# A change to a kernel

A Trainium2 kernel in Tile for eight cores. Each change is traced through the code before it is run; then its result is given, and at the end why.

## The inputs

From the reference program:

~~~python
kernel_name = 'mk_seq_postln_d2_jaxref_r8_c0657c'
~~~

The reference program's inputs, by name, type and shape, before any split over the cores:

~~~text
L0_attn_x: bfloat16 [4, 512, 256]
L0_attn_Wq: bfloat16 [256, 2048]
L0_attn_Wkv: bfloat16 [256, 1024]
L0_attn_Wo: bfloat16 [2048, 256]
L0_ffn_SU_ug: bfloat16 [256]
L0_ffn_SU_dp: bfloat16 [1024]
L0_ffn_Wscale_ug: bfloat16 [2048]
L0_ffn_Wscale_dp: bfloat16 [256]
L0_ffn_W_up: bfloat16 [1024, 256]
L0_ffn_W_gate: bfloat16 [1024, 256]
L0_ffn_W_down: bfloat16 [256, 1024]
L1_attn_w_attn: bfloat16 [256, 768]
L1_attn_w_proj: bfloat16 [256, 256]
L1_ffn_w_gate: bfloat16 [256, 8]
L1_ffn_w_gate_up: bfloat16 [8, 256, 256]
L1_ffn_w_down: bfloat16 [8, 128, 256]
L1_ffn_w_sh_gate_up: bfloat16 [256, 1024]
L1_ffn_w_sh_down: bfloat16 [512, 256]
~~~

## The kernel

This version passes the check below.

~~~python
from contextlib import ExitStack, nullcontext
import numpy as np
import ml_dtypes
import concourse.bass as bass
import concourse.tile as tile
from concourse import mybir
from concourse.kernels.custom_comms.operand import DstId, remote_transfer
from concourse.kernels.custom_comms.mesh import tile_mesh_allgather_device
from concourse.libnrt import (
    TRN2_NUM_CORES_PER_NODE,
    PhysicalAddress,
    get_dma_mask_from_physical,
    logical_to_physical_core_id,
)
F32 = mybir.dt.float32
BF16 = mybir.dt.bfloat16
AF = mybir.ActivationFunctionType
ALU = mybir.AluOpType
LOW, HIGH = 1e-15, 1e15
CHIP = [list(range(8))]
EIGHT = ("core_a", "core_b", "hbm")
def input_shard_spec():
    return {
        "L0_attn_x": (("core_a", "core_b"), None, None),
        "L0_ffn_W_up": (EIGHT, None),
        "L0_ffn_W_gate": (EIGHT, None),
        "L0_ffn_W_down": (EIGHT, None),
        "L0_ffn_Wscale_dp": (EIGHT,),
    }
NODE = TRN2_NUM_CORES_PER_NODE
def _pair_plan(node_id_4):
    phys = [logical_to_physical_core_id(lg, node_id_4, trn_type="TRN2") for lg in range(NODE)]
    plan = {}
    for lg, ps in enumerate(phys):
        pd = phys[lg ^ 1]
        free = get_dma_mask_from_physical(ps, pd)
        engines = [e for e in range(16) if free >> e & 1][:8]
        assert len(engines) == 8
        plan[ps] = (pd, sum(1 << e for e in engines))
    return plan
def _hadamard(n):
    h = np.ones((1, 1), np.float32)
    while h.shape[0] < n:
        h = np.block([[h, h], [h, -h]])
    return h
def _constants():
    eye = np.eye(128, dtype=np.float32)
    had = _hadamard(128)
    rot = np.zeros((128, 128), np.float32)
    for m in range(128):
        if m % 64 < 32:
            rot[m + 32, m] = -1.0
        else:
            rot[m - 32, m] = 1.0
    mats = np.concatenate([eye, rot, had, -had], axis=1)
    inv = 1.0 / 10000.0 ** (np.arange(0, 64, 2, dtype=np.float32) / np.float32(64))
    ang = np.arange(512, dtype=np.float32)[:, None] * inv[None, :].astype(np.float32)
    cos = np.concatenate([np.cos(ang)] * 4, axis=1).T
    sin = np.concatenate([np.sin(ang)] * 4, axis=1).T
    tab = np.zeros((2, 128, 2, 4, 2, 64), np.float32)
    for j in range(2):
        for o in range(2):
            for n, t in enumerate((cos, sin)):
                tab[j, :, n, :, o, :] = t[:, (j ^ o)::2].reshape(128, 4, 64)
    tab = tab.reshape(2, 128, 1024)
    i = np.arange(256)[:, None]
    k = np.arange(256)[None, :]
    full = np.zeros((2, 256, 4, 2, 64), bool)
    for j in range(2):
        full[j, :, :, 0] = (k <= i).reshape(256, 4, 64)
        full[j, :, :, 1] = ((k <= i) if j else (k < i)).reshape(256, 4, 64)
    full = full.reshape(2, 256, 512)
    hidden = 1.0 - full[:, 0:64, 0:128].astype(np.float32)
    p = np.arange(128)
    tri = [hidden[:, p % 64, :]] + [hidden[:, 32 * h + p % 32, :] for h in range(2)]
    eye64 = -1e30 * np.eye(64, dtype=np.float32)
    neg = [eye64[p % 64]] + [eye64[32 * h + p % 32] for h in range(2)]
    neg = np.broadcast_to(np.concatenate(neg, axis=1), (2, 128, 192))
    add = np.where(full, 0.0, -1e38).reshape(2, 2, 128, 512).transpose(0, 2, 1, 3)
    bf = ml_dtypes.bfloat16
    small = np.concatenate([tab] + tri + [neg], axis=2)
    return mats.astype(bf), small.astype(bf), np.ascontiguousarray(add).reshape(2, 128, 1024).astype(bf)
def kernel(tc, ins, outs):
    nc = tc.nc
    out = outs[0]
    V, S, G, T = nc.vector, nc.scalar, nc.gpsimd, nc.tensor
    pid = nc.partition_id()
    par = pid % 2
    other = (pid // 2) * 2 + 1 - par
    mats_np, small_np, add_np = _constants()
    mats_d = nc.inline_tensor(mats_np, name="c_mats")
    small_d = nc.inline_tensor(small_np, name="c_small")
    add_d = nc.inline_tensor(add_np, name="c_add")
    with (
        tc.tile_pool(name="const", bufs=1) as cp,
        tc.tile_pool(name="act", bufs=1) as ap,
        tc.tile_pool(name="work", bufs=2) as wp,
        tc.tile_pool(name="ps_s", bufs=2, space=bass.MemoryType.PSUM) as ps_s,
        tc.tile_pool(name="ps_a", bufs=2, space=bass.MemoryType.PSUM) as ps_a,
        tc.tile_pool(name="ps_b", bufs=2, space=bass.MemoryType.PSUM) as ps_b,
    ):
        banks = {"a": [ps_a], "b": [ps_b], "ab": [ps_a, ps_b]}
        stream = ["a", 0]
        def glued(first):
            return nullcontext() if first else tc.high_priority(offset=1000)
        def on(name):
            stream[0] = name
        stage = tc.tile_pool(name="stage", bufs=1)
        sp_ = stage.__enter__()
        def mtile(shape, dt=F32, name="mt"):
            pools = banks[stream[0]]
            stream[1] += 1
            return pools[stream[1] % len(pools)].tile(shape, dt, tag="m", name=name)
        def otile(shape, name="ot"):
            return mtile(shape, F32, name)
        def stile(shape, name="st"):
            full = ps_s.tile([128, 1024], F32, tag="s", name=name)
            return full[:, 0:512].rearrange("p (u n) -> p u n", u=2)
        zt = cp.tile([128, 512], BF16, name="zt")
        V.memset(zt[:], 0.0)
        warm = ps_s.tile([128, 1024], F32, tag="s", name="warm")
        for _ in range(8):
            T.matmul(warm[:, 0:512], zt[:, 0:128], zt[:], start=True, stop=True)
        mats = cp.tile([128, 512], BF16, name="mats")
        xall = cp.tile([128, 2, 2, 256], BF16, name="xall")
        xv = ins["L0_attn_x"][0].rearrange("(t p j) d -> p t j d", p=128, j=2)
        wkv = cp.tile([128, 2, 1024], BF16, name="wkv")
        wqr = sp_.tile([128, 2, 2048], BF16, name="wqr")
        wq = cp.tile([128, 2, 4, 4, 2, 64], BF16, name="wq")
        small = cp.tile([128, 1600], BF16, name="small")
        wkv_v = ins["L0_attn_Wkv"].rearrange("(k p) n -> p k n", p=128)
        wq_v = ins["L0_attn_Wq"].rearrange("(k p) n -> p k n", p=128)
        ld = nc.scalar.dma_start
        ld2 = nc.sync.dma_start
        ld(out=mats[:, 0:256], in_=mats_d[:, 0:256])
        ld(out=wqr[:, :, 0:512], in_=wq_v[:, :, 0:512])
        ld(out=wkv[:, :, 0:256], in_=wkv_v[:, :, 0:256])
        def ld_x(t):
            for o in range(2):
                src = bass.ds(1 - par, 1) if o else bass.ds(par, 1)
                ld2(out=xall[:, o, t], in_=xv[:, t, src, :].rearrange("p j d -> p (j d)"))
        ld_x(0)
        ld2(out=small[:], in_=small_d[bass.ds(par, 1)].rearrange("j p n -> p (j n)"))
        ld2(out=wqr[:, :, 512:1024], in_=wq_v[:, :, 512:1024])
        ld2(out=wkv[:, :, 512:1024], in_=wkv_v[:, :, 512:1024])
        ld2(out=wkv[:, :, 256:512], in_=wkv_v[:, :, 256:512])
        for b in range(2, 4):
            ld2(out=wqr[:, :, 512 * b:512 * b + 512], in_=wq_v[:, :, 512 * b:512 * b + 512])
        ld2(out=mats[:, 256:512], in_=mats_d[:, 256:512])
        ld_x(1)
        tab = small[:, 0:1024].rearrange("p (c n) -> p c n", c=2)
        tri = small[:, 1024:1408].rearrange("p (v n) -> p v n", v=3)
        neg = small[:, 1408:1600].rearrange("p (v n) -> p v n", v=3)
        ident = mats[:, 0:128]
        rotm = mats[:, 128:256]
        had = mats[:, 256:384]
        nhad = mats[:, 384:512]
        wo = cp.tile([128, 16, 256], BF16, name="wo")
        wo_v = ins["L0_attn_Wo"].rearrange("(k p) n -> p k n", p=128)
        for b in range(2):
            ld2(out=wo[:, 8 * b:8 * b + 8], in_=wo_v[:, 8 * b:8 * b + 8])
        wud = cp.tile([128, 2, 256], BF16, name="wud")
        ld2(out=wud[:, 0], in_=ins["L0_ffn_W_up"][:, :])
        ld2(out=wud[:, 1], in_=ins["L0_ffn_W_gate"][:, :])
        wdn = cp.tile([32, 1024], BF16, name="wdn")
        ld2(out=wdn[:], in_=ins["L0_ffn_W_down"][:, :])
        sc_ug = cp.tile([128, 2], BF16, name="sc_ug")
        ld2(out=sc_ug[:], in_=ins["L0_ffn_Wscale_ug"].rearrange("(u c p) -> p u c", u=2, p=128)[:, :, bass.ds(pid, 1)].rearrange("p u c -> p (u c)"))
        sc_dp = cp.tile([32, 1], BF16, name="sc_dp")
        ld2(out=sc_dp[:], in_=ins["L0_ffn_Wscale_dp"].rearrange("(p u) -> p u", u=1))
        su_ug = cp.tile([128, 2], BF16, name="su_ug")
        ld2(out=su_ug[:], in_=ins["L0_ffn_SU_ug"].rearrange("(k p) -> p k", p=128))
        su_dp = cp.tile([128, 8], BF16, name="su_dp")
        ld2(out=su_dp[:], in_=ins["L0_ffn_SU_dp"].rearrange("(k p) -> p k", p=128))
        wa = cp.tile([128, 2, 768], BF16, name="wa")
        ld2(out=wa[:], in_=ins["L1_attn_w_attn"].rearrange("(k p) n -> p k n", p=128))
        wpj = cp.tile([128, 2, 256], BF16, name="wpj")
        ld2(out=wpj[:], in_=ins["L1_attn_w_proj"].rearrange("(k p) n -> p k n", p=128))
        wr = cp.tile([128, 2, 8], BF16, name="wr")
        ld2(out=wr[:], in_=ins["L1_ffn_w_gate"].rearrange("(k p) n -> p k n", p=128))
        wgu = cp.tile([128, 2, 8, 256], BF16, name="wgu")
        for k in range(2):
            ld2(out=wgu[:, k], in_=ins["L1_ffn_w_gate_up"][:, 128 * k:128 * k + 128, :].rearrange("e p n -> p e n"))
        wsg = cp.tile([128, 2, 1024], BF16, name="wsg")
        ld2(out=wsg[:], in_=ins["L1_ffn_w_sh_gate_up"].rearrange("(k p) n -> p k n", p=128))
        wd = cp.tile([128, 12, 256], BF16, name="wd")
        ld2(out=wd[:, 0:8], in_=ins["L1_ffn_w_down"].rearrange("e p n -> p e n"))
        ld2(out=wd[:, 8:12], in_=ins["L1_ffn_w_sh_down"].rearrange("(k p) n -> p k n", p=128))
        mhalf = cp.tile([128, 1], F32, name="mhalf")
        V.memset(mhalf[:], -0.5)
        ones = cp.tile([128, 1], F32, name="ones")
        V.memset(ones[:], 1.0)
        onesb = cp.tile([128, 1], BF16, name="onesb")
        V.memset(onesb[:], 1.0)
        PW = (256, 512)
        Pt = []
        for t in range(2):
            Pt.append([])
            for k in range(2):
                p_ = cp.tile([128, 8, PW[t]], BF16, name=f"P{t}{k}")
                z = PW[t] - 128
                G.memset(p_[:, :, z:z + 64], 0.0)
                Pt[t].append(p_)
        v0 = cp.tile([128, 4, 8, 65], BF16, name="v0")
        G.memset(v0[:, :, :, 64:65], 1.0)
        v1 = cp.tile([128, 4, 16, 17], BF16, name="v1")
        G.memset(v1[:, :, :, 16:17], 1.0)
        wkp = cp.tile([128, 2, 16, 32], BF16, name="wkp")
        wqp = cp.tile([128, 2, 16, 32], BF16, name="wqp")
        xT = ap.tile([128, 2, 4, 2, 64], BF16, name="xT")
        kr = ap.tile([128, 4, 512], BF16, name="kr")
        qr = ap.tile([128, 4, 4, 256], BF16, name="qr")
        rec = ap.tile([128, 96], F32, name="rec")
        rec0 = rec[:, 0:64].rearrange("p (t h) -> p t h", t=2)
        rec1 = rec[:, 64:96].rearrange("p (t h) -> p t h", t=2)
        oT = ap.tile([128, 2, 16, 128], BF16, name="oT")
        xb = [ap.tile([128, 2, 256], BF16, name=f"xb{n}") for n in range(4)]
        xl = [ap.tile([128, 2, 256], BF16, name=f"xl{n}") for n in range(2)]
        x1T = ap.tile([128, 2, 2, 128], BF16, name="x1T")
        x2s = ap.tile([128, 2, 2, 128], BF16, name="x2s")
        x3T = ap.tile([128, 2, 2, 128], BF16, name="x3T")
        x2g = [ap.tile([128, 256], BF16, name=f"x2g{t}") for t in range(2)]
        fin = [ap.tile([128, 8, 256], BF16, name=f"fin{t}") for t in range(2)]
        flags = ap.tile([128, 8, 2], BF16, name="flags")
        xo = ap.tile([128, 2, 256], BF16, name="xo")
        aT = ap.tile([128, 2, 8, 128], BF16, name="aT")
        actm = ap.tile([128, 2, 12, 128], BF16, name="actm")
        cmb = ap.tile([128, 2, 8], F32, name="cmb")
        q1 = ap.tile([128, 4, 256], BF16, name="q1")
        k1 = ap.tile([128, 4, 512], BF16, name="k1")
        o1 = ap.tile([128, 2, 256], BF16, name="o1")
        o1T = ap.tile([128, 2, 2, 128], BF16, name="o1T")
        def x_trans(t):
            for o in range(2):
                pt = mtile([128, 2, 128], BF16, "xTp")
                for k in range(2):
                    T.transpose(pt[:, k], xall[:, o, t, 128 * k:128 * k + 128], ident)
                V.tensor_copy(xT[:, :, 2 * t:2 * t + 2, o, :], pt[:].rearrange("p k (a n) -> p k a n", a=2))
        def rope(parts):
            raws, rots = [], []
            for (dst, src_ps, cos, sin, view, eng) in parts:
                raw = wp.tile([128, 512], BF16, tag="raw", name="raw")
                with tc.high_priority(offset=200):
                    S.copy(raw[:], src_ps[:])
                raws.append(raw)
                a = wp.tile([128, 512], BF16, tag="ra", name="ra")
                eng.tensor_tensor(view(a[:]), view(raw[:]), cos, ALU.mult)
                rots.append(a)
            for n, (dst, src_ps, cos, sin, view, eng) in enumerate(parts):
                rp = mtile([128, 512], F32, "rp")
                turned = T.matmul(rp[:], rotm, raws[n][:], start=True, stop=True)
                b_ = wp.tile([128, 512], BF16, tag="rb", name="rb")
                V.tensor_tensor(view(b_[:]), view(rp[:]), sin, ALU.mult)
                V.tensor_tensor(dst, view(rots[n][:]), view(b_[:]), ALU.add)
            return turned
        def k_part(t, b2, eng=None):
            kp = mtile([128, 512], F32, "kp")
            for bb in range(2):
                b = 2 * b2 + bb
                for k in range(2):
                    T.matmul(kp[:, 256 * bb:256 * bb + 256], wkv[:, k, 128 * b:128 * b + 128], xT[:, k, 2 * t:2 * t + 2].rearrange("p a o n -> p (a o n)"), start=k == 0, stop=k == 1)
            cs = [tab[:, c, 256 * t:256 * t + 256].unsqueeze(1).broadcast_to([128, 2, 256]) for c in range(2)]
            return (kr[:, 2 * b2:2 * b2 + 2, 256 * t:256 * t + 256], kp, cs[0], cs[1], lambda u: u.rearrange("p (b n) -> p b n", b=2), eng or V)
        def k_proj(t, b2):
            rope([k_part(t, b2)])
        def v_proj(a):
            vp = mtile([128, 512], F32, "vp")
            for k in range(2):
                T.matmul(vp[:], xT[:, k, a].rearrange("p o n -> p (o n)"), wkv[:, k, 512:1024], start=k == 0, stop=k == 1)
            S.copy(v0[:, a, :, 0:64], vp[:].rearrange("p (h d) -> p h d", h=8))
        def wq_order(b, eng):
            for k in range(2):
                eng.tensor_copy(wq[:, k, b].rearrange("p i r d -> p r i d"), wqr[:, k, 512 * b:512 * b + 512].rearrange("p (r i d) -> p r i d", r=2, i=4))
        tq = tab.rearrange("p c (a o n) -> p c a o n", a=4, o=2)[:, :, :, 0, :]
        def q_part(t, b, eng=None):
            qp = mtile([128, 512], F32, "qp")
            for i in range(4):
                for k in range(2):
                    T.matmul(qp[:, 128 * i:128 * i + 128], wq[:, k, b, i].rearrange("p r d -> p (r d)"), xT[:, k, 2 * t:2 * t + 2, 0, :], start=k == 0, stop=k == 1)
            cs = [tq[:, c, 2 * t:2 * t + 2, :].unsqueeze(1).broadcast_to([128, 4, 2, 64]) for c in range(2)]
            return (qr[:, b, :, 128 * t:128 * t + 128].rearrange("p i (a n) -> p i a n", a=2), qp, cs[0], cs[1], lambda u: u.rearrange("p (i a n) -> p i a n", i=4, a=2), eng or V)
        def q_proj(t, b):
            return rope([q_part(t, b)])
        UNITS = {0: [(0, 0, 128, 0, True), (1, 192, 64, 64, True)],
                 1: [(0, 0, 128, 128, False), (1, 128, 128, 128, False), (2, 256, 128, 128, True), (3, 448, 64, 192, True)]}
        def p_blocks(P, h, t):
            return [(a, P[:, h, 128 * a:128 * a + 128]) for a in range(2 if t == 0 else 4)]
        def score_units(P, t, mms, scale, variants, pos_of, units=None):
            for (a, off, w, q0, masked) in UNITS[t] if units is None else [UNITS[t][u] for u in units]:
                sp = ps_s.tile([128, 1024], F32, tag="s", name="sp")[:].rearrange("p (r n) -> p r n", r=2)
                so = [sp[:, r, 0:4 * w].rearrange("p (i n) -> p i n", i=4) for r in range(2)]
                if t and len(variants) == 2:
                    T.matmul(sp[:, 0, :], zt[:, 0:128], zt[:], start=True, stop=True)
                todo = [mms(r, a, slice(q0, q0 + w)) for r in range(2)]
                for n in range(len(todo[0])):
                    for r in range(2):
                        isl, kk, qq, pos = todo[r][n]
                        with glued(n + r == 0):
                            T.matmul(so[r][:, isl], kk, qq, start=n == 0, stop=not masked and n == len(todo[0]) - 1, tile_position=pos)
                if masked:
                    for v in variants:
                        for r in range(2):
                            p0 = pos_of(r)
                            rows = 64 if len(variants) == 1 else 32
                            with glued(False):
                              T.matmul(so[r][:, :, 0:64], tri[p0:p0 + rows, v], neg[p0:p0 + rows, v].unsqueeze(1).broadcast_to([rows, 4, 64]), start=False, stop=v == variants[-1], tile_position=(p0, 0))
                S.activation(P[:, :, off:off + w].rearrange("p (r i) n -> p r i n", r=2), sp[:, :, 0:4 * w].rearrange("p r (i n) -> p r i n", i=4), AF.Exp, scale=scale)
        osbs = {}
        def norm0(t, b, r, op):
            if r == 0:
                osbs[t, b] = wp.tile([128, 512], BF16, tag="osb", name="osb")
            osb = osbs[t, b]
            c0 = 8 * b + 4 * r
            V.reciprocal(rec0[:, t, c0:c0 + 4], op[:, :, 64])
            V.tensor_tensor(
                osb[:, 256 * r:256 * r + 256].rearrange("p (h d) -> p h d", h=4), op[:, :, 0:64],
                rec0[:, t, c0:c0 + 4].unsqueeze(2).broadcast_to([128, 4, 64]), ALU.mult)
        def attn0(t, b):
            P = Pt[t][b % 2]
            def mms(r, a, qs):
                h = slice(64 * r, 64 * r + 64)
                return [(slice(0, 4), kr[h, b, 128 * a:128 * a + 128], qr[h, b, :, qs], (64 * r, 0))]
            score_units(P, t, mms, 0.125, [0], lambda r: 64 * r)
        def av0(t, b):
            P = Pt[t][b % 2]
            for r in range(2):
                op = otile([128, 4, 65], "op")
                for i in range(4):
                    blks = p_blocks(P, 4 * r + i, t)
                    for n, (a, l) in enumerate(blks):
                        with glued(i + n == 0):
                            T.matmul(op[:, i], l, v0[:, a, 2 * b + r, :], start=n == 0, stop=n == len(blks) - 1)
                norm0(t, b, r, op)
        def o_trans(t, b):
            tp = mtile([128, 4, 128], BF16, "otp")
            for c in range(4):
                with glued(c == 0):
                    T.transpose(tp[:, c], osbs[t, b][:, 128 * c:128 * c + 128], ident)
            S.copy(oT[:, t, 4 * b:4 * b + 4, :], tp[:])
        def residual(ps, res, low=None):
            T.matmul(ps[:], ident, res, start=True, stop=False)
            if low is not None:
                T.matmul(ps[:], ident, low, start=False, stop=False)
        def layernorm(yy, dst, low=None):
            st = wp.tile([128, 6], F32, tag="st", name="st")
            mv = wp.tile([128, 2], F32, tag="mv", name="mv")
            rs = wp.tile([128, 1], F32, tag="rs", name="rs")
            V.bn_stats(st[:], yy)
            V.bn_aggr(mv[:], st[:])
            V.tensor_scalar(rs[:], mv[:, 1:2], 1e-5, None, ALU.add)
            G.tensor_tensor(rs[:], rs[:], mhalf[:], ALU.pow)
            V.tensor_scalar(dst, yy, mv[:, 0:1], rs[:, 0:1], ALU.subtract, ALU.mult)
            if low is not None:
                full = wp.tile([128, 256], F32, tag="full", name="full")
                V.tensor_scalar(full[:], yy, mv[:, 0:1], rs[:, 0:1], ALU.subtract, ALU.mult)
                G.tensor_tensor(low, full[:], dst, ALU.subtract)
        def to_T(src, dst, rhs=None, n=0):
            raw = mtile([128, 256], F32, "tT")
            for _ in range(n):
                T.matmul(raw[:], zt[:, 0:128], rhs, start=True, stop=True)
            pt = raw[:].bitcast(BF16)[:, 0:256].rearrange("p (k n) -> p k n", k=2)
            for k in range(2):
                T.transpose(pt[:, k], src[:, 128 * k:128 * k + 128], ident)
            V.tensor_copy(dst, pt)
        def wo_ln(t):
            aps = mtile([128, 256], F32, "aps")
            residual(aps, xall[:, 0, t])
            for c in range(16):
                T.matmul(aps[:], oT[:, t, c], wo[:, c], start=False, stop=c == 15)
            layernorm(aps[:], xb[0][:, t], xl[0][:, t])
            to_T(xb[0][:, t], x1T[:, t], oT[:, t, 14:16], 8 if t else 0)
        def glu(dst, gu):
            th = wp.tile([128, 256], F32, tag="th", name="th")
            S.activation(th[:], gu[:, 0], AF.Tanh, scale=0.5)
            m = wp.tile([128, 256], BF16, tag="gm", name="gm")
            V.scalar_tensor_tensor(m[:], th[:], 1.0, gu[:, 0], ALU.add, ALU.mult)
            V.scalar_tensor_tensor(dst, m[:], 0.5, gu[:, 1], ALU.mult, ALU.mult)
        def ffn0(t, gw):
            for c2 in range(4):
                gu = otile([128, 2, 256], "gu")
                for u in range(2):
                    for cc in range(2):
                        c = 2 * c2 + cc
                        for k in range(2):
                            w0 = 256 * k + 128 * (1 - u)
                            T.matmul(gu[:, u, 128 * cc:128 * cc + 128], gw[:, c, w0:w0 + 128], x1T[:, t, k], start=k == 0, stop=k == 1)
                glu(aT[:, t, 2 * c2:2 * c2 + 2].rearrange("p c n -> p (c n)"), gu)
            dn = mtile([128, 256], F32, "dn")
            residual(dn, xb[0][:, t], xl[0][:, t])
            for c in range(8):
                T.matmul(dn[:], aT[:, t, c], gw[:, :, 512 + 32 * c:512 + 32 * c + 32], start=False, stop=c == 7)
            layernorm(dn[:], xb[1][:, t], xl[1][:, t])
            to_T(xb[1][:, t], x2s[:, t], aT[:, t, 6:8], 8 if t else 0)
        plans = [_pair_plan(0), _pair_plan(1)]
        def exchange(t, cc, sem):
            for arm in tc.SwitchCoreId([mybir.EngineType.Pool], n=NODE if plans[0] == plans[1] else 4 * NODE):
                dst, engines = plans[arm.node_id_4 & 1][arm.pa.phys]
                pa = PhysicalAddress.from_phys(dst)
                cc.remote_dma_fused([remote_transfer(
                    dst_ids=[DstId(rid=pa.rid, pnc=pa.pnc)], dma_engine_mask=engines, remote_sem=sem.sem,
                    src=x2s[:, t].rearrange("p k n -> p (k n)"), dst=x2g[t][:])])
            cc.wait_inc(sem, 8, acquire=[x2g[t][:]])
        def q_one(t):
            qp = mtile([128, 4, 128], F32, "q1p")
            for g in range(4):
                for k in range(2):
                    T.matmul(qp[:, g], wqp[:, k, 4 * g:4 * g + 4, :].rearrange("p h d -> p (h d)"), x2s[:, t, k], start=k == 0, stop=k == 1)
            (S.copy if t else V.tensor_copy)(q1[:, :, 128 * t:128 * t + 128], qp[:])
        def kv_one(t, o):
            src = x2g[t][:].rearrange("p (k n) -> p k n", k=2) if o else x2s[:, t]
            kp = mtile([128, 4, 128], F32, "k1p")
            for g in range(4):
                for k in range(2):
                    T.matmul(kp[:, g], wkp[:, k, 4 * g:4 * g + 4, :].rearrange("p h d -> p (h d)"), src[:, k], start=k == 0, stop=k == 1)
            (S.copy if t or o else V.tensor_copy)(k1[:, :, 256 * t:256 * t + 256].rearrange("p g (a o n) -> p g a o n", a=2, o=2)[:, :, :, o, :], kp[:].rearrange("p g (a n) -> p g a n", a=2))
            vp = mtile([128, 2, 256], F32, "v1p")
            hs = slice(64 * o, 64 * o + 64)
            for aa in range(2):
                for k in range(2):
                    T.matmul(vp[hs, aa], src[:, k, 64 * aa:64 * aa + 64], wa[:, k, 512:768], start=k == 0, stop=k == 1, tile_position=(0, 64 * o))
            V.tensor_copy(v1[hs, 2 * t:2 * t + 2, :, 0:16], vp[hs].rearrange("p a (h d) -> p a h d", h=16))
        def qkv1(t):
            q_one(t)
            kv_one(t, 0)
            kv_one(t, 1)
        def norm1(t, rp_, op):
            rv = rec1[:, t, 8 * rp_:8 * rp_ + 8]
            V.reciprocal(rv, op[:, :, 16])
            for r in range(2):
                V.tensor_tensor(
                    o1[:, t].rearrange("p (g x d) -> p g x d", g=4, x=4)[:, :, 2 * rp_ + r, :],
                    op[:, 4 * r:4 * r + 4, 0:16],
                    rv[:, 4 * r:4 * r + 4].unsqueeze(2).broadcast_to([128, 4, 16]), ALU.mult)
        def attn1(t, rp_, units=None):
            P = Pt[t][rp_]
            def mms(r, a, qs):
                p0 = 32 * (2 * rp_ + r)
                hs = slice(p0, p0 + 32)
                return [(g, k1[hs, g, 128 * a:128 * a + 128], q1[hs, g, qs], (p0, 0)) for g in range(4)]
            score_units(P, t, mms, 0.25, [1, 2], lambda r: 32 * (2 * rp_ + r), units)
        def av1(t, rp_):
            P = Pt[t][rp_]
            op = otile([128, 8, 17], "op1")
            for r in range(2):
                for g in range(4):
                    blks = p_blocks(P, 4 * r + g, t)
                    for n, (a, l) in enumerate(blks):
                        with glued(r + g + n == 0):
                            T.matmul(op[:, 4 * r + g], l, v1[:, a, 4 * g + 2 * rp_ + r, :], start=n == 0, stop=n == len(blks) - 1)
            norm1(t, rp_, op)
        def proj_ln(t):
            to_T(o1[:, t], o1T[:, t])
            pj = mtile([128, 256], F32, "pj")
            residual(pj, xb[1][:, t], xl[1][:, t])
            for k in range(2):
                T.matmul(pj[:], o1T[:, t, k], wpj[:, k], start=False, stop=k == 1)
            layernorm(pj[:], xb[2][:, t])
            to_T(xb[2][:, t], x3T[:, t], o1T[:, t], 8 if t else 0)
        def router(t):
            lg = mtile([128, 8], F32, "lg")
            for k in range(2):
                T.matmul(lg[:], x3T[:, t, k], wr[:, k], start=k == 0, stop=k == 1)
            lgs = wp.tile([128, 8], F32, tag="lgs", name="lgs")
            V.tensor_copy(lgs[:], lg[:])
            m8 = wp.tile([128, 8], F32, tag="m8", name="m8")
            V.max(m8[:], lgs[:])
            nm = wp.tile([128, 1], F32, tag="nm", name="nm")
            V.tensor_scalar(nm[:], m8[:, 0:1], -1.0, None, ALU.mult)
            ee = wp.tile([128, 8], F32, tag="ee", name="ee")
            S.activation(ee[:], lgs[:], AF.Exp, bias=nm[:, 0:1])
            sel = wp.tile([128, 8], F32, tag="sel", name="sel")
            sm = wp.tile([128, 1], F32, tag="sm", name="sm")
            V.scalar_tensor_tensor(sel[:], lgs[:], m8[:, 1:2], ee[:], ALU.is_ge, ALU.mult, accum_out=sm[:])
            V.reciprocal(sm[:], sm[:])
            V.tensor_scalar(cmb[:, t], sel[:], sm[:, 0:1], 0.5, ALU.mult, ALU.mult)
        def moe(t):
            wsv = wsg[:].rearrange("p k (u c n) -> p k c u n", u=2, c=4)
            if t:
                on("a")
            router(t)
            if t:
                mo = mtile([128, 256], F32, "mo")
                residual(mo, xb[2][:, t])
            on("b")
            done = []
            n = 4 if t else 2
            def flip(act, e0, copy):
                pt = mtile([128, n, 128], BF16, "actT")
                for c in range(n):
                    T.transpose(pt[:, c], act[:, c], ident)
                copy(actm[:, t, e0:e0 + n], pt[:])
                done.extend(range(e0, e0 + n))
                if t:
                    down(e0 + n == 8)
            def down(final):
                for e in done:
                    T.matmul(mo[:], actm[:, t, e], wd[:, e], start=False, stop=final and e == done[-1])
                done.clear()
            last = None
            for e0 in [8, 0, 4] if t else [8, 10, 0, 2, 4, 6]:
                if t:
                    gu = ps_s.tile([128, 1024], F32, tag="s", name="gu")
                else:
                    gu = mtile([128, 512], F32, "gu")
                gv = gu[:].rearrange("p (c u n) -> p c u n", c=n, u=2)
                for h in range(0, n, 2):
                    e = e0 + h
                    for k in range(2):
                        w = wgu[:, k, e:e + 2, :].rearrange("p c (u n) -> p c u n", u=2) if e < 8 else wsv[:, k, e - 8:e - 6]
                        T.matmul(gv[:, h:h + 2], x3T[:, t, k], w, start=k == 0, stop=k == 1)
                th = wp.tile([128, n, 128], F32, tag=f"th{t}", name="th")
                S.activation(th[:], gv[:, :, 0], AF.Tanh, scale=0.5)
                m = wp.tile([128, n, 128], BF16, tag=f"gm{t}", name="gm")
                V.scalar_tensor_tensor(m[:], th[:], 1.0, gv[:, :, 0], ALU.add, ALU.mult)
                act = wp.tile([128, n, 128], BF16, tag=f"act{t}", name="act")
                if e0 < 8 and not t:
                    for c in range(n):
                        V.scalar_tensor_tensor(act[:, c], m[:, c], cmb[:, t, e0 + c:e0 + c + 1], gv[:, c, 1], ALU.mult, ALU.mult)
                elif e0 < 8:
                    uc = wp.tile([128, n, 128], BF16, tag=f"uc{t}", name="uc")
                    for c in range(n):
                        S.activation(uc[:, c], gv[:, c, 1], AF.Copy, scale=cmb[:, t, e0 + c:e0 + c + 1])
                    V.tensor_tensor(act[:], m[:], uc[:], ALU.mult)
                else:
                    V.scalar_tensor_tensor(act[:], m[:], 0.5, gv[:, :, 1], ALU.mult, ALU.mult)
                if last:
                    flip(*last)
                last = (act, e0, S.copy if e0 == 8 or not t else V.tensor_copy)
            flip(*last)
            if not t:
                mo = mtile([128, 256], F32, "mo")
                residual(mo, xb[2][:, t])
                down(True)
            layernorm(mo[:], xo[:, t])
        ov = out.rearrange("b (t p j) d -> t p b (j d)", p=128, j=2)
        def store(t):
            for b in range(2):
                (nc.sync, nc.scalar)[b].dma_start(
                    out=ov[t, :, 2 * b:2 * b + 2],
                    in_=fin[t][:, 4 * b:4 * b + 4].rearrange("p (b j) d -> p b (j d)", j=2))
        def finish(t, cc, sem):
            inc = cc.remote_dma_broadcast_einops(fin[t][:], xo[:, t], remote_sem=sem, repeat="R p f -> S p R f")
            cc.wait_inc(sem, inc, acquire=[fin[t][:]])
            store(t)
        def guard(cc, sem):
            good = wp.tile([128, 96], F32, tag="good", name="good")
            V.tensor_scalar(good[:], rec[:], LOW, None, ALU.is_ge)
            both = wp.tile([128, 96], F32, tag="good", name="both")
            cnt = wp.tile([128, 1], F32, tag="cnt", name="cnt")
            V.scalar_tensor_tensor(both[:], rec[:], HIGH, good[:], ALU.is_le, ALU.mult, accum_out=cnt[:])
            flag = cp.tile([128, 2], BF16, name="flag")
            V.tensor_scalar(flag[:], cnt[:, 0:1].broadcast_to([128, 2]), 95.5, None, ALU.is_lt)
            inc = cc.remote_dma_broadcast_einops(flags[:], flag[:], remote_sem=sem, repeat="R p f -> S p R f")
            cc.wait_inc(sem, inc, acquire=[flags[:]])
        def count_bad():
            tot = mtile([1, 16], F32, "tot")
            T.matmul(tot[:], onesb[:], flags[:].rearrange("p r f -> p (r f)"), start=True, stop=True)
            bad = cp.tile([1, 1], F32, name="bad")
            V.reduce_max(bad[:], tot[:], axis=mybir.AxisListType.X)
            badi = cp.tile([1, 1], mybir.dt.int32, name="badi")
            V.tensor_copy(badi[:], bad[:])
            return badi
        def slow_rows(sl, lhs, keys, pos, hide, scale, vs, dst):
            sp = mtile([128, 512], F32, "slow_s")
            T.matmul(sp[:], lhs, keys, start=True, stop=True, tile_position=pos)
            sm = sl.tile([128, 512], F32, tag="sm", name="slow_m")
            V.tensor_tensor(sm[:], sp[:], hide, ALU.add)
            mx = sl.tile([128, 1], F32, tag="mx", name="slow_x")
            V.reduce_max(mx[:], sm[:], axis=mybir.AxisListType.X)
            V.tensor_scalar(sm[:], sm[:], mx[:, 0:1], None, ALU.subtract)
            pe = sl.tile([128, 512], BF16, tag="pe", name="slow_e")
            S.activation(pe[:], sm[:], AF.Exp, scale=scale)
            pt = mtile([128, 4, 128], BF16, "slow_t")
            for a in range(4):
                T.transpose(pt[:, a], pe[:, 128 * a:128 * a + 128], ident)
            ps = sl.tile([128, 4, 128], BF16, tag="ps", name="slow_p")
            V.tensor_copy(ps[:], pt[:])
            for a in range(4):
                T.matmul(dst, ps[:, a], vs(a), start=a == 0, stop=a == 3)
        def slow_path(sl):
            hide = sl.tile([128, 2, 512], BF16, name="slow_h")
            nc.sync.dma_start(out=hide[:], in_=add_d[bass.ds(par, 1)].rearrange("j p (t n) -> p (j t) n", t=2))
            on("a")
            for t in range(2):
                qs = slice(128 * t, 128 * t + 128)
                for b in range(4):
                    for r in range(2):
                        hs = slice(64 * r, 64 * r + 64)
                        on("b")
                        op = otile([128, 4, 65], "slow_o")
                        on("a")
                        for i in range(4):
                            slow_rows(sl, qr[hs, b, i, qs], kr[hs, b, :], (64 * r, 0), hide[:, t], 0.125, lambda a: v0[:, a, 2 * b + r, :], op[:, i])
                        norm0(t, b, r, op)
                    o_trans(t, b)
                wo_ln(t)
                ffn0(t, gw)
            for t in range(2):
                tile_mesh_allgather_device(tc, fin[t][:], x2s[:, t].rearrange("p k n -> p (k n)"), "R p f -> S p R f", replica_groups=CHIP)
                V.tensor_copy(x2g[t][:], fin[t][:, bass.ds(other, 1), :].rearrange("p r n -> p (r n)"))
            for t in range(2):
                qkv1(t)
            for t in range(2):
                qs = slice(128 * t, 128 * t + 128)
                for rp_ in range(2):
                    on("b")
                    op = otile([128, 8, 17], "slow_o1")
                    on("a")
                    for r in range(2):
                        p0 = 32 * (2 * rp_ + r)
                        hs = slice(p0, p0 + 32)
                        for g in range(4):
                            slow_rows(sl, q1[hs, g, qs], k1[hs, g, :], (p0, 0), hide[:, t], 0.25, lambda a: v1[:, a, 4 * g + 2 * rp_ + r, :], op[:, 4 * r + g])
                    norm1(t, rp_, op)
                proj_ln(t)
                moe(t)
                tile_mesh_allgather_device(tc, fin[t][:], xo[:, t], "R p f -> S p R f", replica_groups=CHIP)
                store(t)
        def ffn_prep():
            sug = cp.tile([128, 2], F32, name="sug")
            V.tensor_scalar(sug[:], su_ug[:], 1.0 / 16.0, None, ALU.mult)
            sud = cp.tile([128, 8], F32, name="sud")
            V.tensor_scalar(sud[:], su_dp[:], 1.0 / 32.0, None, ALU.mult)
            scf = cp.tile([128, 2], F32, name="scf")
            V.tensor_copy(scf[:], sc_ug[:])
            sdf = cp.tile([32, 1], F32, name="sdf")
            V.tensor_copy(sdf[:], sc_dp[:])
            wus = cp.tile([128, 2, 256], BF16, name="wus")
            for u in range(2):
                V.tensor_scalar(wus[:, u], wud[:, u], scf[:, u:u + 1], None, ALU.mult)
            wds = cp.tile([32, 1024], BF16, name="wds")
            V.tensor_scalar(wds[:], wdn[:], sdf[:, 0:1], None, ALU.mult)
            mine = cp.tile([128, 768], BF16, name="mine")
            pt = mtile([128, 2, 2, 128], BF16, "upT")
            for u in range(2):
                for k in range(2):
                    T.transpose(pt[:, k, u], wus[:, u, 128 * k:128 * k + 128], ident)
            wT = cp.tile([128, 2, 256], BF16, name="wT")
            V.tensor_copy(wT[:], pt[:].rearrange("p k u n -> p k (u n)"))
            hp = mtile([128, 2, 256], F32, "hp")
            for f in range(2):
                for k in range(2):
                    T.matmul(hp[:, f], nhad if f and k else had, wT[:, k], start=k == 0, stop=k == 1)
            for f in range(2):
                V.tensor_scalar(mine[:, 256 * f:256 * f + 256], hp[:, f], sug[:, f:f + 1], None, ALU.mult)
            pd = mtile([128, 8, 32], BF16, "dT")
            for c in range(8):
                T.transpose(pd[:, c], wds[:, 128 * c:128 * c + 128], ident[0:32, 0:32])
            dT = cp.tile([128, 8, 32], BF16, name="dT_sb")
            V.tensor_copy(dT[:], pd[:])
            hd = mtile([128, 8, 32], F32, "hd")
            for i in range(8):
                for c in range(8):
                    T.matmul(hd[:, i], nhad if bin(i & c).count("1") % 2 else had, dT[:, c], start=c == 0, stop=c == 7)
            V.tensor_tensor(mine[:, 512:768].rearrange("p (i o) -> p i o", i=8), hd[:], sud[:].unsqueeze(2).broadcast_to([128, 8, 32]), ALU.mult)
            return mine
        gw = cp.tile([128, 8, 768], BF16, name="gw")
        with tc.collective(replica_groups=CHIP, shared_outs=[gw[:]] + [t_[:] for t_ in x2g + fin + [flags]], sems=6) as cc:
            on("ab")
            x_trans(0)
            wq_order(0, V)
            first = rope([k_part(0, 0), q_part(0, 0)])
            for b in range(1, 4):
                wq_order(b, G)
            attn0(0, 0)
            with tc.issue_after(first.ins):
                q_proj(0, 1)
            v_proj(0)
            v_proj(1)
            attn0(0, 1)
            k_proj(0, 1)
            placed = q_proj(0, 2)
            av0(0, 0)
            attn0(0, 2)
            q_proj(0, 3)
            av0(0, 1)
            with tc.issue_after(placed.ins):
                x_trans(1)
                mine = ffn_prep()
            inc = cc.remote_dma_broadcast_einops(gw[:], mine[:], remote_sem=cc.sems[0], repeat="R p f -> S p R f")
            cc.wait_inc(cc.sems[0], inc, acquire=[gw[:]])
            G.memset(wkp[:], 0.0)
            G.tensor_copy(wkp[:, :, :, 0:16], wa[:, :, 256:512].rearrange("p k (h d) -> p k h d", h=16))
            G.memset(wqp[:], 0.0)
            G.tensor_copy(wqp[:, :, :, 0:16], wa[:, :, 0:256].rearrange("p k (h d) -> p k h d", h=16))
            attn0(0, 3)
            k_proj(1, 0)
            o_trans(0, 0)
            o_trans(0, 1)
            av0(0, 2)
            q_proj(1, 0)
            av0(0, 3)
            o_trans(0, 2)
            o_trans(0, 3)
            v_proj(2)
            v_proj(3)
            on("b")
            wo_ln(0)
            ffn0(0, gw)
            exchange(0, cc, cc.sems[1])
            q_one(0)
            kv_one(0, 0)
            on("a")
            q_proj(1, 1)
            attn0(1, 0)
            k_proj(1, 1)
            attn0(1, 1)
            q_proj(1, 2)
            av0(1, 0)
            q_proj(1, 3)
            attn0(1, 2)
            av0(1, 1)
            o_trans(1, 0)
            attn0(1, 3)
            av0(1, 2)
            o_trans(1, 1)
            av0(1, 3)
            o_trans(1, 2)
            o_trans(1, 3)
            on("b")
            wo_ln(1)
            ffn0(1, gw)
            exchange(1, cc, cc.sems[2])
            q_one(1)
            kv_one(1, 0)
            on("a")
            kv_one(0, 1)
            for rp_ in range(2):
                attn1(0, rp_)
            for rp_ in range(2):
                av1(0, rp_)
            proj_ln(0)
            for units in ((0, 1), (2, 3)):
                for rp_ in range(2):
                    attn1(1, rp_, units)
                    if units == (0, 1) and rp_ == 1:
                        on("b")
                        kv_one(1, 1)
                        on("a")
            for rp_ in range(2):
                av1(1, rp_)
            with tc.high_priority(offset=2000):
                proj_ln(1)
            on("b")
            guard(cc, cc.sems[5])
            moe(0)
            finish(0, cc, cc.sems[3])
            with tc.high_priority(offset=2000):
                moe(1)
            on("a")
            finish(1, cc, cc.sems[4])
            badi = count_bad()
        last = {i.engine: i for i in nc.cur_bb.bb.instructions if i.engine in mybir.ALL_ENGINES}
        with ExitStack() as order:
            for ins_ in last.values():
                order.enter_context(tc.issue_after(ins_))
            count = nc.values_load(badi[:], min_val=0, max_val=128)
        stage.__exit__(None, None, None)
        with tc.tile_pool(name="slow", bufs=1) as sl:
            with tc.If(count != 0):
                slow_path(sl)
~~~

## The check

Each version is built for the chip and then run in the instruction-level simulator with its race detector on. The run must end, and the outputs must be finite and agree with the reference within bounds. A version can fail by a data race, a semaphore race, a deadlock, NaN or inf, wrong values, a read of memory that it has not written, or a refusal by the build. The simulator fills memory that was never written with NaN and refuses most reads of bytes that still belong to an earlier tile. Tile gives a tile its slot at its first write; tiles of one tag take their slots in the order in which the code first writes them, while other ready work may be reordered; a deadlock over slots is found when the kernel is built.

## Change 1, to the kernel above

~~~diff
--- before.py
+++ after.py
@@ -347,8 +347,7 @@
             rs = wp.tile([128, 1], F32, tag="rs", name="rs")
             V.bn_stats(st[:], yy)
             V.bn_aggr(mv[:], st[:])
-            V.tensor_scalar(rs[:], mv[:, 1:2], 1e-5, None, ALU.add)
-            G.tensor_tensor(rs[:], rs[:], mhalf[:], ALU.pow)
+            G.tensor_scalar(rs[:], mv[:, 1:2], 1e-5, -0.5, ALU.add, ALU.pow)
             V.tensor_scalar(dst, yy, mv[:, 0:1], rs[:, 0:1], ALU.subtract, ALU.mult)
             if low is not None:
                 full = wp.tile([128, 256], F32, tag="full", name="full")
~~~

### Trace

1. One hunk, in `layernorm`. Removed: `V.tensor_scalar(rs[:], mv[:, 1:2], 1e-5, None, ALU.add)` and `G.tensor_tensor(rs[:], rs[:], mhalf[:], ALU.pow)`. Added: `G.tensor_scalar(rs[:], mv[:, 1:2], 1e-5, -0.5, ALU.add, ALU.pow)`. Touched: pool `wp` tags `mv` and `rs` (bufs=2), and `mhalf`, which loses its only reader. No PSUM bank, semaphore, shape or index changes.

2. Value. The old pair gave rs = var + 1e-5, then rs ** -0.5. The new line applies op0 = add with 1e-5 and op1 = pow with -0.5, in the argument order used by `V.tensor_scalar(cmb[:, t], sel[:], sm[:, 0:1], 0.5, ALU.mult, ALU.mult)`. So (var + 1e-5) ** -0.5 results. Could reversed operands give (-0.5) ** x? In `V.tensor_scalar(dst, yy, mv[:, 0:1], rs[:, 0:1], ALU.subtract, ALU.mult)` the tensor is the left operand, yy - mean, and pow on that pattern has the tensor as its base. With var at or above 0, the base is at least 1e-5, so the result is at most about 316: finite, no NaN.

3. Operands on GpSimd. The Trainium skill's PSUM page bars GpSimd from PSUM. Is any operand there? `mv` and `rs` are `wp.tile` in SBUF, [128, 2] and [128, 1] F32. The PSUM reader `V.bn_stats(st[:], yy)` stays on Vector, as does the `dst` line that reads `yy`. `mv[:, 1:2]` starts 4 bytes into its tile and is fp32, so it is element-aligned.

4. Is pow legal in a GpSimd tensor_scalar with two immediates? The passing code shows pow on GpSimd only as `tensor_tensor`, with a column of -0.5 from `mhalf`, and no other `G.tensor_scalar` appears. The detour through `mhalf` could hint at a refusal of the scalar form. The Trainium skill does not say which ALU operations GpSimd accepts in a tensor_scalar. The printed lines neither prove a refusal nor exclude one; this stays the open risk.

5. Ordering into the new instruction. Who writes `mv` before GpSimd reads it? `V.bn_aggr(mv[:], st[:])` writes both columns. The read names the same tile, so the tracked read-after-write gets a Vector-to-GpSimd wait. Then `V.tensor_scalar(dst, ...)` reads `rs` on Vector after a GpSimd write, the same crossing as before. Neighbours on GpSimd: the optional `G.tensor_tensor(low, full[:], dst, ALU.subtract)` follows and depends on Vector. Core k of GpSimd reads only its own 16 partitions, and the old GpSimd read of `rs` written by Vector is gone, so no cross-core read is introduced.

6. Slots. Layernorm calls, first trips: `wo_ln(0)`, `ffn0(0, gw)`; a middle one, `wo_ln(1)`; the last, `moe(1)`. `rs` alternates between two slots. Call 3 takes call 1's slot and waits for that call's `V.tensor_scalar(dst, ...)` and, where `low` is given, the `full` line. First write of `rs` moves from Vector to GpSimd. Could GpSimd, blocked on that slot, hold back something call 1 needs? Call 1's readers are Vector instructions that need only call 1's own rs, already produced ahead of it on GpSimd. No cycle. `mv` now has an additional GpSimd reader, which runs before the Vector readers that consume `rs`, so its release is not delayed beyond them.

7. GpSimd queue and exchanges. `exchange` and the broadcasts use Pool. The removed GpSimd pow stood at the same place in the text, so the new instruction replaces it one for one. The chain x2s ← layernorm ← rs still precedes `exchange(0, ...)`, and no increment or wait is removed.

8. `mhalf` is still allocated and written by `V.memset(mhalf[:], -0.5)`, with no reader. A written but unread tile in the bufs=1 const pool needs no one to release its slot, since its tag is unique. Space is unchanged.

9. Slow path: `slow_path` calls the same `layernorm` inside the `If`, through `wo_ln`, `ffn0`, `proj_ln` and `moe`; the same reasoning holds there, with no new tile.

10. Weighing. Numerics, ordering and slots close. The riskiest new access is GpSimd's read of `mv[:, 1:2]`, closed by `V.bn_aggr(mv[:], st[:])` on the same tile. The one remaining doubt is a build refusal of pow in this instruction form on GpSimd; nothing printed establishes it, and pow itself already runs on that engine. The forecast is a pass, with refusal as the alternative.

Verdict before the run: it passes the check (chance of passing: 62 in 100).

### Result

The version was refused by the build.

~~~text
AssertionError: tensor_scalar on nc.gpsimd: op0=add and op1=pow must each be one of bypass, add, subtract, mult, max, min, is_equal, is_gt, is_ge, is_le, is_lt, the Pool engine's TENSOR_SCALAR op set (neuron-cc: NCC_IXCG966 "Instruction engine check failed (Pool)"; a bit-vector op pair is a Vector-engine-only form there, NCC_IBIR766). not_equal and the bit-vector ops run on nc.vector.tensor_scalar; divide, pow, mod and abs_max on neither engine's tensor_scalar
~~~

## Why change 1 failed

Another version passed the same check. Against the failing version (the hunks that bear on the fault; 3 others are left out):

~~~diff
--- before.py
+++ after.py
@@ -347,7 +347,8 @@
             rs = wp.tile([128, 1], F32, tag="rs", name="rs")
             V.bn_stats(st[:], yy)
             V.bn_aggr(mv[:], st[:])
-            G.tensor_scalar(rs[:], mv[:, 1:2], 1e-5, -0.5, ALU.add, ALU.pow)
+            V.tensor_scalar(rs[:], mv[:, 1:2], 1e-5, None, ALU.add)
+            G.tensor_tensor(rs[:], rs[:], mhalf[:], ALU.pow)
             V.tensor_scalar(dst, yy, mv[:, 0:1], rs[:, 0:1], ALU.subtract, ALU.mult)
             if low is not None:
                 full = wp.tile([128, 256], F32, tag="full", name="full")
~~~

The message names the pair itself: `tensor_scalar on nc.gpsimd: op0=add and op1=pow`. The change replaced two instructions by `G.tensor_scalar(rs[:], mv[:, 1:2], 1e-5, -0.5, ALU.add, ALU.pow)`.

The rule comes from the message, not from a skill page: each operation of a GpSimd `tensor_scalar` must be one of bypass, add, subtract, mult, max, min, is_equal, is_gt, is_ge, is_le, is_lt. `add` is on that list and `pow` is not, so the builder's assertion fails when the call in `layernorm` is built. The message adds that `pow` is on neither engine's `tensor_scalar`, so moving the line to `V` would not have helped either.

In the passing kernel the same power was legal because it was another instruction form: `G.tensor_tensor(rs[:], rs[:], mhalf[:], ALU.pow)`, with the exponent held in `mhalf`, after `V.tensor_scalar(rs[:], mv[:, 1:2], 1e-5, None, ALU.add)`, a Vector add.

The printed hunk of the repair restores exactly these two lines and removes the illegal pair. That is a cure: no illegal form is left in `layernorm`, and the check is not bypassed.

On a chip. The build refuses this version, so no program exists and nothing reaches a chip.

The trace in hindsight. Step 4 reached the right place and quoted the clue, the passing code's `tensor_tensor` with "a column of -0.5 from `mhalf`", then left it open. Step 10 assumed that "pow itself already runs on that engine" carries over from one instruction form to another; the message shows that the set of operations belongs to `tensor_scalar`.

The printed code pointed that way. A whole [128, 1] column is filled by `V.memset(mhalf[:], -0.5)` only to feed that power, although `tensor_scalar` takes immediates and is used on the lines directly before and after that power, and no `tensor_scalar` in the file uses `pow`. That is strong evidence rather than proof; the list itself is only in the message.

Step 2's claim that the tensor is the base of `pow` was inferred from subtract and is not run. Step 8's remark that space is unchanged holds. Steps 3, 5, 6 and 7 name no fault that the message contradicts, but no run tested them. The trace named no second fault.

To carry over. When an edit folds an ALU operation into another instruction form, check that operation against the set allowed for that form on that engine; `pow` in a GpSimd `tensor_tensor` does not license it in `tensor_scalar`.
